# A change to a kernel

A Trainium2 kernel in raw Bass. Each change is traced through the code before it is run; then its result is given, and at the end why.

## The inputs

The reference program's inputs, by name, type and shape:

~~~text
L0_attn_x: float32 [16, 256, 256]
L0_attn_nu_log: float32 [32]
L0_attn_theta_log: float32 [32]
L0_attn_B_re: float32 [32, 256]
L0_attn_B_im: float32 [32, 256]
L0_attn_C_re: float32 [256, 32]
L0_attn_C_im: float32 [256, 32]
L0_attn_D: float32 [256]
L0_ffn_proj1: float32 [1024, 256]
L0_ffn_proj1_bias: float32 [1024]
L0_ffn_proj2: float32 [256, 1024]
L0_ffn_proj2_bias: float32 [256]
L0_ffn_gate_w: float32 [256, 8]
L1_attn_Wq: float32 [256, 3072]
L1_attn_Wkv_a: float32 [256, 128]
L1_attn_kv_norm_w: float32 [64]
L1_attn_Wkv_b: float32 [64, 4096]
L1_attn_Wo: float32 [2048, 256]
L1_ffn_base_w: float32 [256, 256]
L1_ffn_base_b: float32 [256]
L1_ffn_router_w: float32 [8, 256]
L1_ffn_router_b: float32 [8]
L1_ffn_lora_A: float32 [8, 256, 16]
L1_ffn_lora_B: float32 [8, 16, 256]
~~~

## The kernel

This version passes the check below. Parts that the changes do not touch are left out, as marked.

~~~python
from contextlib import ExitStack
import numpy as np
import concourse.bass as bass
from concourse import mybir
F32 = mybir.dt.float32
F32R = mybir.dt.float32r
I32 = mybir.dt.int32
ALU = mybir.AluOpType
ACT = mybir.ActivationFunctionType
AX = mybir.AxisListType
NB = 16
T = 256
D = 256
NH = 16
NT = NB * T // 128
NC = NB // 2
# ... lines 17 to 21 left out
class Program:
# ... lines 23 to 26 left out
        self.count = {}
        self.sems = {}
    def put(self, engine, name, waits, *instructions):
        step = 16 if engine == "D" else 1
        key = f"{name}_{engine}"
        if key not in self.sems:
            self.sems[key] = self.ctx.enter_context(self.nc.semaphore(key))
            self.count[key] = 0
        self.count[key] += step
        self.queue[engine].append((list(waits), instructions, key, step))
        return key, self.count[key]
    def run(self, engine, e):
        seen = {}
        for waits, instructions, key, step in self.queue[engine]:
# ... lines 41 to 47 left out
class Ring:
    def __init__(self, buffers):
        self.buffers = buffers
        self.readers = [[] for _ in buffers]
        self.n = 0
    def take(self):
        i = self.n % len(self.buffers)
        self.n += 1
        assert self.readers[i] is not None, "taken again before its readers were named"
        r, self.readers[i] = self.readers[i], None
        return i, self.buffers[i], r
    def free(self, i, *readers):
        self.readers[i] = list(readers)
class Turns:
    def __init__(self, count, first):
        self.count = count
# ... lines 64 to 70 stand in the diff
          baset, lorab, loraa, routert, out):
    ctx = ExitStack()
    with ctx:
        p = Program(nc, ctx)
        put = p.put
        def sb(name, shape, dt=F32, where=ctx):
            return where.enter_context(nc.sbuf_tensor(name, shape, dt))
        X = sb("X", [128, NT, D])
        CONST = sb("CONST", [128, 128 + 256 + 128 + 2])
# ... lines 80 to 84 left out
        sgn = CONST[:, 512:513]
        sgnc = CONST[:, 513:514]
        VEC = sb("VEC", [128, OFF_END])
        rope_c = sb("rope_c", [128, 2, 2, 32])
        rope_s = sb("rope_s", [128, 2, 2, 32])
# ... lines 90 to 96 left out
        stage = [sb(f"stage{i}", [128, 2048], F32, l0) for i in range(3)]
        stk = sb("stk", [128, 2, 512], F32, l0)
        w1h = sb("w1h", [128, 2, 1024], F32R, l0)
        w1l = sb("w1l", [128, 2, 1024], F32R, l0)
        w2h = sb("w2h", [128, 8, D], F32R, l0)
        w2l = sb("w2l", [128, 8, D], F32R, l0)
        bh = sb("bh", [128, 2, 128], F32R, l0)
        bl = sb("bl", [128, 2, 128], F32R, l0)
        B1 = sb("B1", [128, 8], F32, l0)
        RR = sb("RR", [128, D], F32, l0)
# ... lines 107 to 113 left out
        tsn = sb("tsn", [128, T], F32, l0)
        tci = sb("tci", [128, T], F32, l0)
        tsi = sb("tsi", [128, T], F32, l0)
        g1 = sb("g1", [128, T], F32, l0)
        g2 = sb("g2", [128, T], F32, l0)
        gs = sb("gs", [128, T], F32, l0)
        Z = [sb(f"Z{i}", [128, T], F32, l0) for i in range(2)]
        z0 = sb("z0", [128, 4, D], F32, l0)
        th0 = sb("th0", [128, 2, D], F32, l0)
        par = sb("par", [128, 64], F32, l0)
        pari = sb("pari", [128, 4], I32, l0)
        st0 = sb("st0", [128, 4, 6], F32, l0)
        mv0 = sb("mv0", [128, 4, 2], F32, l0)
        rs0 = sb("rs0", [128, 5, 4], F32, l0)
# ... lines 128 to 133 stand in the diff
        q2b = [sb(f"q2b{i}", [128, 4, 2, 32], F32, l1) for i in range(3)]
        SM = [sb(f"SM{i}", [128, 512], F32, l1) for i in range(3)]
        PP = [sb(f"PP{i}", [128, 512], F32, l1) for i in range(4)]
# ... lines 137 to 163 stand in the diff
            return put("D", name, waits, lambda e: e.dma_start(dst, src))
        d_x = [None] * NC
# ... lines 166 to 180 stand in the diff
            load_x(c)
        def split(waits, src, hi, lo, name):
            a = put("S", name + "h", waits, lambda e: e.activation(hi, src, ACT.Copy))
            b = put("V", name + "l", [*waits, a],
                    lambda e: e.tensor_tensor(lo, src, hi.bitcast(F32), ALU.subtract))
            return a, b
        def drain(steps):
            for _ in steps:
                pass
        def rsqrt(waits, v, eps, name, t, ti):
            half, y, a = t[:, 0, :], t[:, 4, :], t[:, 1, :]
            c = put("V", name, waits, lambda e: e.tensor_scalar(half, v, eps, None, ALU.add))
            c = put("V", name, [c], lambda e: e.tensor_scalar(
                ti, half.bitcast(I32), -0.5, 1597463007.0, ALU.mult, ALU.add))
            src = ti.bitcast(F32)
            yield
            for n in range(4):
                dst = y if n == 3 else t[:, 2 + n % 2, :]
                c = put("V", name, [c], lambda e, s=src: e.tensor_tensor(a, s, s, ALU.mult))
                c = put("V", name, [c], lambda e: e.tensor_tensor(a, a, half, ALU.mult))
                yield
                c = put("V", name, [c], lambda e: e.tensor_scalar(a, a, -0.5, 1.5, ALU.mult, ALU.add))
                c = put("V", name, [c], lambda e, s=src, d=dst: e.tensor_tensor(d, s, a, ALU.mult))
                src = dst
                yield
            return c
        def col(i, n=1):
            return par[:, i:i + n]
        def vp(c, f):
            return put("V", "par", c, f)
        def ts(dst, src, a, b, o1, o2=ALU.bypass):
            return lambda e: e.tensor_scalar(dst, src, a, b, o1, o2)
        def tt(dst, a, b, o):
            return lambda e: e.tensor_tensor(dst, a, b, o)
        MAGIC = 12582912.0
        LN2_HI, LN2_LO = 0.693145751953125, 1.42860682030941723212e-6
        INV_LN2 = 1.4426950408889634
        def exact_exp(c, src, dst, n, base):
            k, r, q, w = (col(base + n * i, n) for i in range(4))
            c = vp([*c], ts(r, src, -87.0, 88.0, ALU.max, ALU.min))
            c = vp([c], ts(k, r, INV_LN2, MAGIC, ALU.mult, ALU.add))
# ... lines 222 to 309 stand in the diff
        k_xn = [None] * NC
        k_xt = [None] * NC
        turned = [None] * NC
        def l0_norm(c):
            q = c % 2
            w = [d_x[c]]
            a = put("V", "bn", w + ([k_xn[c - 1]] if c else []),
                    *[lambda e, i=i: e.bn_stats(st0[:, i, :], X[:, 4 * c + i, :]) for i in range(4)])
            a = put("V", "bn", [a], *[lambda e, i=i: e.bn_aggr(mv0[:, i, :], st0[:, i, :]) for i in range(4)])
            yield
            a = yield from rsqrt([a], mv0[:, :, 1], LN_EPS, "ln0", rs0, ri0[:, :])
            k_xn[c] = put("V", "xn", [a, *xn_r[q]], *[
                lambda e, i=i: e.tensor_scalar(xn[q][:, i, :], X[:, 4 * c + i, :], mv0[:, i, 0:1],
                                               rs0[:, 4, i:i + 1], ALU.subtract, ALU.mult)
                for i in range(4)])
        def l0_turn(c, k):
            q = c % 2
            i, bk, free = tbank.take()
            t = put("T", "tx", [k_xn[c], d_const, *free], *[
                lambda e, j=j: e.transpose(bk[:, 128 * j:128 * j + 128],
                                           xn[q][:, j, 128 * k:128 * k + 128], ident) for j in range(4)])
            h, l = split([t, *xt_r[q]], bk[:, :], xh[q][:, k, :], xl[q][:, k, :], "xt")
            tbank.free(i, h, l)
            k_xt[c] = [h, l]
            turned[c] = [t]
        def three(dst, wh, wl, mh, ml, first, last, skip=False):
# ... lines 336 to 342 left out
        g_prev = []
        def l0_scan(c):
            nonlocal g_prev
            q = c % 2
            i, bk, free = ubank.take()
            m = []
            for k in range(2):
                m += three(bk[:, :], bh[:, k, :], bl[:, k, :], xh[q][:, k, :], xl[q][:, k, :], k == 0, k == 1)
            u = put("T", "bu", [*k_b, *k_xt[c], *free], *m)
            ks = []
# ... lines 353 to 365 stand in the diff
                r = slice(64 * b, 64 * b + 64)
                w = [a, *z_r[b]]
                put("V", "rot", w, lambda e, r=r, b=b: e.tensor_tensor(
                    Z[b][0:64, :], gs[r, :], tc[r, :], ALU.mult))
                zs.append(put("V", "rot", [], lambda e, r=r, b=b: e.tensor_tensor(
                    Z[b][64:128, :], gs[r, :], tsn[r, :], ALU.mult)))
            g_prev = [zs[-1]]
# ... lines 373 to 376 left out
        def l0_y(c, b):
# ... lines 378 to 385 left out
            g = put("G", "dx", [k_xn[c], d_vec, *turned[c]], lambda e: e.tensor_tensor(
                s0[:, 2 * b:2 * b + 2, :], s0[:, 2 * b:2 * b + 2, :], db, ALU.mult))
            v = put("V", "sy", [y, g], lambda e: e.tensor_tensor(
                s0[:, 2 * b:2 * b + 2, :], bk[:, :].rearrange("p (a d) -> p a d", a=2),
                s0[:, 2 * b:2 * b + 2, :], ALU.add))
# ... lines 391 to 397 left out
        def l0_up(c, hb):
            q = c % 2
            i, bk, free = fbank.take()
            m = []
            sl = slice(128 * hb, 128 * hb + 128)
# ... lines 403 to 409 stand in the diff
                hs[v][:, :], bk[:, :], ACT.Gelu, bias=B1[:, hb:hb + 1]))
            fbank.free(i, g)
            a, b = split([g, *h_r[r]], hs[v][:, :], hh[r][:, :], hl[r][:, :], "hs")
            hs_r[v] = [a, b]
            k_h[(c, hb)] = (r, a, b)
            return t
        z_free = []
        def l0_down(c, hb):
            nonlocal z_free
            r, a, b = k_h[(c, hb)]
            m = []
            for t in range(4):
                dst = obank[t // 2][:, 256 * (t % 2):256 * (t % 2) + 256]
                sl = slice(128 * t, 128 * t + 128)
# ... lines 424 to 430 stand in the diff
        def l0_out(c, t):
            nonlocal z_free, th_prev
            z_free = []
            s0 = xn[c % 2]
            for b in range(2):
                sl = slice(2 * b, 2 * b + 2)
                bb = VEC[:, OFF_B2:OFF_B2 + D].unsqueeze(1).broadcast_to([128, 2, D])
                z = put("V", "z0", [t, d_vec, *z_prev[b]], lambda e, b=b, sl=sl: e.tensor_tensor(
                    z0[:, sl, :], obank[b][:, :].rearrange("p (a d) -> p a d", a=2), bb, ALU.add))
                z_free.append(z)
            for b in range(2):
                sl = slice(2 * b, 2 * b + 2)
                xs = slice(4 * c + 2 * b, 4 * c + 2 * b + 2)
                th = put("S", "th0", [z_free[b], *th_prev], lambda e, sl=sl: e.activation(
                    th0[:, :, :], z0[:, sl, :], ACT.Tanh, scale=0.5))
                a = put("V", "x1", [th], lambda e, sl=sl: e.scalar_tensor_tensor(
                    z0[:, sl, :], th0[:, :, :], 1.0, z0[:, sl, :], ALU.add, ALU.mult))
                th_prev = [a]
                a = put("V", "x1", [a, s_tok[b]], lambda e, sl=sl: e.tensor_tensor(
                    s0[:, sl, :], s0[:, sl, :], z0[:, sl, :], ALU.mult))
                a = put("V", "x1", [a], lambda e, sl=sl, xs=xs: e.scalar_tensor_tensor(
                    X[:, xs, :], s0[:, sl, :], 0.5, X[:, xs, :], ALU.mult, ALU.add))
# ... lines 453 to 462 stand in the diff
            a = put("S", "wr", [d_wqr], lambda e: e.activation(
                wq_hi[:, :, :, 64:128], src, ACT.Copy, scale=-SCALE))
            b = put("V", "wr", [a], lambda e: e.scalar_tensor_tensor(
                wq_lo[:, :, :, 64:128], src, -SCALE, wq_hi[:, :, :, 64:128].bitcast(F32),
                ALU.mult, ALU.subtract))
            free2[2] = [a, b]
# ... lines 469 to 484 left out
            b = put("V", "wn", [t, a], lambda e: e.scalar_tensor_tensor(
                lo, src, -SCALE, hi.bitcast(F32), ALU.mult, ALU.subtract))
# ... lines 487 to 524 left out
        def rope_tables():
            toks = []
            for q in range(2):
                for j in range(2):
                    toks.append(put("G", "rt", [d_const], lambda e, q=q, j=j: e.tensor_copy(
                        rope_c[:, q, j, :], cosT[q])))
                    toks.append(put("G", "rt", [], lambda e, q=q, j=j: e.tensor_scalar(
                        rope_s[:, q, j, :], sinT[q], 1.0 if j == 0 else -1.0, 1.0, ALU.mult, ALU.mult)))
            return toks[-1]
        k_rt = rope_tables()
        fill = {
            (1, 1): w_rope,
            (1, 3): lambda: (load_nope(0), load_nope(1), load_m()),
            (2, 4): lambda: w_nope(0, 0), (2, 6): lambda: w_nope(0, 1),
            (3, 1): lambda: w_nope(1, 0), (3, 3): lambda: w_nope(1, 1),
            (3, 4): w_m,
            (3, 5): lambda: (load_o(0), load_o(1)),
# ... lines 542 to 610 stand in the diff
                                       for i in range(2)])
            yield
            a = yield from rsqrt([a], mv1[:, :, 1], LN_EPS, "ln1", rs1, ri1[:, :])
            k = put("V", "yn", [a, *r_yn.readers(b)], *[
                lambda e, i=i: e.tensor_scalar(yn[q][:, i, :], X[:, 2 * b + i, :], mv1[:, i, 0:1],
                                               rs1[:, 4, i:i + 1], ALU.subtract, ALU.mult)
                for i in range(2)])
            r_ln.free(b, k)
            B[b] = {"yn": k, "qt": {}}
        def l1_turn(b):
            q = b % 2
            i, bk, free = tb.take()
            t = put("T", "ty", [B[b]["yn"], *free], *[
                lambda e, k=k, j=j: e.transpose(bk[:, 256 * k + 128 * j:256 * k + 128 * j + 128],
                                                yn[q][:, j, 128 * k:128 * k + 128], ident)
                for k in range(2) for j in range(2)])
            src = bk[:, :].rearrange("p (k n) -> p k n", k=2)
            hi, lo = yh[b % 3][:, :, :], yl[b % 3][:, :, :]
            h = put("S", "yth", [t, *r_yx.readers(b)], lambda e: e.activation(hi, src, ACT.Copy))
            r_yn.free(b, t)
            def low():
                l = put("V", "ytl", [t, h, *r_yx.readers(b)],
                        lambda e: e.tensor_tensor(lo, src, hi.bitcast(F32), ALU.subtract))
                tb.free(i, h, l)
                B[b]["yt"] = [h, l]
            later(low)
        def l1_misc(b, t):
            nonlocal bs_free
            q = b % 2
            sl = slice(128 * t, 128 * t + 128)
# ... lines 641 to 646 left out
            c_ = put("S", "mi", [a, *r_mlt.readers(b)], lambda e: e.activation(
# ... lines 648 to 650 left out
            for k in range(2):
                m += three(bsk[:, 256 * t:256 * t + 256], yh[b % 3][:, k, sl], yl[b % 3][:, k, sl],
                           wm_hi[:, k, 264:520], wm_lo[:, k, 264:520], t == 0 and k == 0, False,
                           skip=True)
            put("T", "ba", bs_free if t == 0 else [], *m)
            B[b][("mi", t)] = c_
        def vk(c, f, name="kv"):
            return put("V", name, c, f)
        def l1_kv(b):
            q = b % 2
# ... lines 661 to 672 stand in the diff
            a = vk([a], lambda e: e.tensor_reduce(lv[:, 0, :], sq[:, :, :], AX.X, ALU.add))
            a = vk([a], lambda e: e.tensor_scalar(lv[:, 1, :], lv[:, 0, :], 1.0 / 64, None, ALU.mult))
            yield
            a = yield from rsqrt([a], lv[:, 1, :], RMS_EPS, "rms", rs2, ri2[:, :])
            kw = VEC[:, OFF_KW:OFF_KW + 64]
            a = put("V", "kvw", [a, *r_kv.readers(b)], *[
                lambda e, t=t: e.scalar_tensor_tensor(KV[b % 4][:, t, 0:64], ML[:, t, 0:64],
                                                      rs2[:, 4, t:t + 1], kw, ALU.mult, ALU.mult)
# ... lines 681 to 692 left out
        def l1_gate(b):
            w = [B[b][("mi", 0)], B[b][("mi", 1)], *r_mlt.readers(b)]
            L, E1, K1, L2, E2, SG, CT_ = (lg[:, i, :, :] for i in range(7))
            n = "gt"
            def bc(v):
                return v.unsqueeze(2).broadcast_to([128, 2, 8])
            def first_of(c, src, top, hot):
                c = vk(c, lambda e: e.tensor_reduce(top, src, AX.X, ALU.max), n)
                c = vk([c], lambda e: e.tensor_tensor(hot, src, bc(top), ALU.is_equal), n)
                yield
                c = vk([c], lambda e: e.tensor_tensor(hot, hot, ramp, ALU.mult), n)
                c = vk([c], lambda e: e.tensor_reduce(lv[:, 4, :], hot, AX.X, ALU.max), n)
                yield
# ... lines 706 to 712 stand in the diff
            c_ = vk([c_], lambda e: e.tensor_tensor(E1, E1, E2, ALU.add), n)
            c_ = vk([c_], lambda e: e.tensor_tensor(L2, L, bc(lv[:, 2, :]), ALU.subtract), n)
            yield
            yield
            c_ = put("S", "gt", [c_], lambda e: e.activation(L2, L2, ACT.Exp))
            for _ in range(6):
                yield
            c_ = vk([c_], lambda e: e.tensor_tensor(E1, E1, L2, ALU.mult), n)
            c_ = vk([c_], lambda e: e.tensor_reduce(lv[:, 5, :], E1, AX.X, ALU.add), n)
            yield
            c_ = vk([c_], lambda e: e.reciprocal(lv[:, 6, :], lv[:, 5, :]), n)
            c_ = vk([c_], lambda e: e.scalar_tensor_tensor(E1, E1, 2.0, bc(lv[:, 6, :]), ALU.mult, ALU.mult), n)
            yield
            c_ = vk([c_], lambda e, t=0: e.tensor_tensor(
# ... lines 727 to 729 left out
            c_ = vk([c_], lambda e: e.tensor_tensor(
# ... lines 731 to 744 left out
        def l1_lora(b):
# ... lines 746 to 753 left out
            z = put("V", "z1", [m, *r_z.readers(b)], lambda e: e.tensor_tensor(
                z1[q][:, :, :], bsk[:, :].rearrange("p (t d) -> p t d", t=2), bb, ALU.add))
            bs_free = [z]
            th = put("S", "th1", [z, *r_w.readers(b)], lambda e: e.activation(
# ... lines 758 to 763 left out
        def l1_q(b, t, g):
            q = b % 2
            sl = slice(128 * t, 128 * t + 128)
# ... lines 767 to 795 left out
        def l1_qt(b, t, g):
            q = b % 2
            n, Q, c1, c3 = B[b][("q", t, g)]
            i, bk, free = tb.take()
            tr = put("T", "tq", [c1, c3, *free], *[
                lambda e, j=j: e.transpose(bk[:, 128 * j:128 * j + 128], Q[:, j, :], ident)
                for j in range(4)])
            qk.free(n, tr)
            e_ = copy(flip(g), "qt", [tr, *r_qt.readers(b)],
                      QT[q][:, t, 4 * g:4 * g + 4, :].rearrange("p h n -> p (h n)"), bk[:, :])
            tb.free(i, e_)
            B[b]["qt"][(t, g)] = e_
        def pair(pi):
            if pi < 2:
# ... lines 810 to 818 stand in the diff
            hd = heads[hf]
            nk = 128 * (qt + 1)
            i, bk, free = sbk.take()
            w = [B[b]["qt"][(qt, h // 4)] for h in hd]
            s = put("T", "s", [B[b]["kt"], *w, *free], *[
                lambda e, j=j, h=h: e.matmul(bk[:, nk * j:nk * j + nk], QT[q][:, qt, h, :],
                                             KT[b % 3][:, 0:nk], start=True, stop=True)
# ... lines 826 to 874 left out
        def l1_pv(b, pi):
# ... lines 876 to 879 left out
            first = pi < 2 or pi % 2 == 0
# ... lines 881 to 895 left out
            if pi < 2 or pi % 2 == 1:
                H = heads[0][0] // 8
                e_ = copy("S" if H else "V", "ot", [m, *r_ot[qt].readers(b)], oT[qt][:, H, :], obk[:, :])
                ob_free = [e_]
# ... lines 900 to 903 left out
        def l1_out(b, qt):
# ... lines 905 to 910 left out
            r_ot[qt].free(b, m)
            a = put("V", "o", [m, B[b]["w"], *r_fo[qt].readers(b)], lambda e: e.tensor_tensor(
                pr[qt][:, :], bk[:, 0:256], w1b[b % 3][:, qt, :], ALU.mult))
            pj.free(i, a)
            f = put("V", "o", [a], lambda e: e.scalar_tensor_tensor(
                fo[qt][:, :], pr[qt][:, :], 0.5, X[:, 2 * b + qt, :], ALU.mult, ALU.add))
            if qt == 1:
                r_w.free(b, f)
            n = 2 * b + qt
# ... lines 920 to 932 stand in the diff
        def start_step():
# ... lines 934 to 961 stand in the diff
            start_step()
            if n < total:
                if m == 0 and nxt < NB:
                    threads.append((l1_gate(nxt), 6))
                if m == 1 and far < NB:
                    threads.append((l1_norm(far), 4))
                if m == 9 and far < NB:
                    threads.append((l1_kv(far), 6))
            for g, per in threads:
# ... lines 971 to 1001 left out
        def _(e):
            p.run("D", e)
            for k in ("out0_D", "out1_D"):
                e.wait_ge(p.sems[k], p.count[k])
        @block.tensor
        def _(e):
            p.run("T", e)
        @block.vector
        def _(e):
            p.run("V", e)
        @block.scalar
        def _(e):
            p.run("S", e)
        @block.gpsimd
        def _(e):
# ... lines 1017 to 1033 left out
def kernel(**inputs):
# ... lines 1035 to 1048 left out
    nuth = np.stack([a["L0_attn_nu_log"], a["L0_attn_theta_log"]], axis=1)
    arrays = {
# ... lines 1051 to 1058 left out
        "nuth": np.tile(nuth, (4, 1)),
# ... lines 1060 to 1073 left out
    for name, v in arrays.items():
        v = np.ascontiguousarray(v)
        feeds[f"in_{name}"] = v
        args.append(nc.dram_tensor(f"in_{name}", v.shape, mybir.dt.from_np(v.dtype),
                                   kind="ExternalInput").ap())
    args.append(nc.dram_tensor("out_0", (128, NT * D), F32, kind="ExternalOutput").ap())
# ... lines 1080 to 1083 left out
~~~

## The check

Each version is built for the chip and then run in the instruction-level simulator with its race detector on. The run must end, and the outputs must be finite and agree with the reference within bounds. A version can fail by a data race, a semaphore race, a deadlock, NaN or inf, wrong values, a read of memory that it has not written, or a refusal by the build. The simulator fills memory that was never written with NaN and refuses most reads of bytes that still belong to an earlier tile.

## Change 1, to the kernel above

~~~diff
--- before.py
+++ after.py
@@ -64,7 +64,7 @@
         self.first = first
         self.named = {}
     def readers(self, n):
-        return self.first if n < self.count else self.named[n - self.count]
+        return self.first(n) if n < self.count else self.named[n - self.count]
     def free(self, n, *readers):
         self.named[n] = list(readers)
 def build(nc, x, consts, vecs, w1t, w2t, b1c, bt, ct, nuth, wqn, wkbt, wqr, wkva, wvbt, wo,
@@ -128,6 +128,30 @@
         ri0 = sb("ri0", [128, 4], I32, l0)
         l0.close()
         l1 = ExitStack()
+        yh = [sb(f"yh{i}", [128, 2, T], F32R, l1) for i in range(2)]
+        yl = [sb(f"yl{i}", [128, 2, T], F32R, l1) for i in range(2)]
+        yn = [sb(f"yn{i}", [128, 2, D], F32, l1) for i in range(2)]
+        ML = sb("ML", [128, 2, 264], F32, l1)
+        MT = sb("MT", [128, 2, 128], F32, l1)
+        KV = [sb(f"KV{i}", [128, 2, 128], F32, l1) for i in range(2)]
+        KT = [sb(f"KT{i}", [128, T], F32, l1) for i in range(2)]
+        kr = sb("kr", [128, 4, 2, 32], F32, l1)
+        sq = sb("sq", [128, 2, 64], F32, l1)
+        lg = sb("lg", [128, 12, 2, 8], F32, l1)
+        lv = sb("lv", [128, 10, 2], F32, l1)
+        st1 = sb("st1", [128, 2, 6], F32, l1)
+        mv1 = sb("mv1", [128, 2, 2], F32, l1)
+        rs1 = sb("rs1", [128, 5, 2], F32, l1)
+        rs2 = sb("rs2", [128, 5, 2], F32, l1)
+        ri1 = sb("ri1", [128, 2], I32, l1)
+        ri2 = sb("ri2", [128, 2], I32, l1)
+        fo = [sb(f"fo{i}", [128, D], F32, l1) for i in range(2)]
+        pr = [sb(f"pr{i}", [128, D], F32, l1) for i in range(2)]
+        z1 = [sb(f"z1{i}", [128, 2, D], F32, l1) for i in range(1)]
+        yh.append(sb("yh2", [128, 2, T], F32R, l1))
+        yl.append(sb("yl2", [128, 2, T], F32R, l1))
+        KV += [sb(f"KV{i}", [128, 2, 128], F32, l1) for i in range(2, 4)]
+        KT.append(sb("KT2", [128, T], F32, l1))
         QT = [sb(f"QT{i}", [128, 2, NH, 128], F32, l1) for i in range(2)]
         QK = [sb(f"QK{i}", [128, 4, 128], F32, l1) for i in range(3)]
         q1b = [sb(f"q1b{i}", [128, 4, 2, 32], F32, l1) for i in range(3)]
@@ -137,27 +161,8 @@
         PT = [sb(f"PT{i}", [128, 512], F32, l1) for i in range(4)]
         st_b = [sb(f"stb{i}", [128, 3, 4], F32, l1) for i in range(4)]
         oT = [sb(f"oT{i}", [128, 2, 512], F32, l1) for i in range(2)]
-        yn = [sb(f"yn{i}", [128, 2, D], F32, l1) for i in range(2)]
-        yh = [sb(f"yh{i}", [128, 2, T], F32R, l1) for i in range(3)]
-        yl = [sb(f"yl{i}", [128, 2, T], F32R, l1) for i in range(3)]
-        KV = [sb(f"KV{i}", [128, 2, 128], F32, l1) for i in range(4)]
-        KT = [sb(f"KT{i}", [128, T], F32, l1) for i in range(3)]
-        ML = sb("ML", [128, 2, 264], F32, l1)
-        MT = sb("MT", [128, 2, 128], F32, l1)
-        kr = sb("kr", [128, 4, 2, 2, 32], F32, l1)
-        sq = sb("sq", [128, 2, 64], F32, l1)
-        lg = sb("lg", [128, 12, 2, 8], F32, l1)
-        lv = sb("lv", [128, 10, 2], F32, l1)
-        st1 = sb("st1", [128, 2, 6], F32, l1)
-        mv1 = sb("mv1", [128, 2, 2], F32, l1)
-        rs1 = sb("rs1", [128, 5, 2], F32, l1)
-        rs2 = sb("rs2", [128, 5, 2], F32, l1)
-        ri1 = sb("ri1", [128, 2], I32, l1)
-        ri2 = sb("ri2", [128, 2], I32, l1)
-        z1 = [sb(f"z1{i}", [128, 2, D], F32, l1) for i in range(2)]
+        z1.append(sb("z11", [128, 2, D], F32, l1))
         w1b = [sb(f"w1b{i}", [128, 2, D], F32, l1) for i in range(3)]
-        fo = [sb(f"fo{i}", [128, D], F32, l1) for i in range(2)]
-        pr = [sb(f"pr{i}", [128, D], F32, l1) for i in range(2)]
         l1.close()
         bank = [ctx.enter_context(nc.psum_tensor(f"bank{i}", [128, 512], F32)) for i in range(8)]
         def load(name, dst, src, waits=()):
@@ -166,15 +171,15 @@
         def load_x(c):
             d_x[c] = load(f"x{c}", X[:, 4 * c:4 * c + 4, :].rearrange("p a b -> p (a b)"),
                           x[:, 4 * c * D:(4 * c + 4) * D])
+        d_nuth = load("nuth", par[:, 0:2], nuth)
         load_x(0)
         d_const = load("const", CONST[:, :], consts)
-        d_nuth = load("nuth", par[:, 0:2], nuth)
         d_w1 = load("w1", stage[0][:, :], w1t)
+        d_b1 = load("b1", B1[:, :], b1c)
+        d_w2 = load("w2", stage[1][:, :], w2t)
         d_bt = load("bt", stk[:, 0, 0:256], bt)
-        d_b1 = load("b1", B1[:, :], b1c)
+        d_ct = load("ct", RR[:, :], ct)
         d_vec = load("vec", VEC[:, :], vecs)
-        d_ct = load("ct", RR[:, :], ct)
-        d_w2 = load("w2", stage[1][:, :], w2t)
         load_x(1)
         d_wqr = load("wqr", stage[2][:, :], wqr)
         for c in range(2, NC):
@@ -222,88 +227,103 @@
             c = vp([c], ts(k, k, MAGIC, None, ALU.subtract))
             c = vp([c], ts(w, k, LN2_HI, None, ALU.mult))
             c = vp([c], tt(r, r, w, ALU.subtract))
+            yield
             c = vp([c], ts(w, k, LN2_LO, None, ALU.mult))
             c = vp([c], tt(r, r, w, ALU.subtract))
+            yield
             c = vp([c], ts(q, r, 1.0 / 5040, 1.0 / 720, ALU.mult, ALU.add))
             for f in (1.0 / 120, 1.0 / 24, 1.0 / 6, 0.5, 1.0, 1.0):
                 c = vp([c], tt(q, q, r, ALU.mult))
                 c = vp([c], ts(q, q, f, None, ALU.add))
+                yield
             c = vp([c], ts(pari[:, 0:n], k, 8388608.0, 1065353216.0, ALU.mult, ALU.add))
             return vp([c], tt(dst, q, pari[:, 0:n].bitcast(F32), ALU.mult))
-        nu, en, theta = col(0), col(2), col(3)
-        c = exact_exp([d_nuth], col(0, 2), col(2, 2), 2, 8)
-        c = vp([c], ts(col(4), en, 1.0, -1.0, ALU.add, ALU.mult))
-        c = exact_exp([c], col(4), col(5), 1, 8)
-        mag = col(5)
-        c = vp([c], ts(col(7), col(4), -87.0, None, ALU.is_gt))
-        c = vp([c], tt(mag, mag, col(7), ALU.mult))
-        c = vp([c], tt(col(6), mag, mag, ALU.mult))
-        c = vp([c], ts(col(6), col(6), -1.0, 1.0, ALU.mult, ALU.add))
-        gt = par[:, 16:21].unsqueeze(2)
-        got = []
-        def keep(steps):
-            got.append((yield from steps))
-        drain(keep(rsqrt([c], col(6), 0.0, "par", gt, pari[:, 0:1])))
-        c = got.pop()
-        c = vp([c], tt(col(6), col(6), par[:, 20:21], ALU.mult))
-        gamma = col(6)
-        c = vp([c], ts(col(24), theta, 0.15915494309189535, MAGIC, ALU.mult, ALU.add))
-        c = vp([c], ts(col(24), col(24), MAGIC, None, ALU.subtract))
-        c = vp([c], ts(col(25), theta, 0.0, None, ALU.add))
-        for part in (6.28125, 0.0019340515136718750, 1.2556659146932927e-06):
-            c = vp([c], ts(col(26), col(24), part, None, ALU.mult))
-            c = vp([c], tt(col(25), col(25), col(26), ALU.subtract))
-        PI = 3.1415925
-        c = vp([c], ts(col(25), col(25), PI, -PI, ALU.min, ALU.max))
-        c = vp([c], ts(col(26), col(25), -1.0, None, ALU.mult))
-        c = vp([c], tt(col(26), col(25), col(26), ALU.max))
-        c = vp([c], ts(col(26), col(26), -1.0, 1.5707963267948966, ALU.mult, ALU.add))
-        c = put("S", "sin", [c], lambda e: e.activation(col(27, 2), col(25, 2), ACT.Sin))
-        ps, pc = col(27), col(28)
-        def unit(c, s, co):
-            c = vp([c], tt(col(30), s, s, ALU.mult))
-            c = vp([c], tt(col(31), co, co, ALU.mult))
-            c = vp([c], tt(col(30), col(30), col(31), ALU.add))
-            c = vp([c], ts(col(30), col(30), -0.5, 1.5, ALU.mult, ALU.add))
-            c = vp([c], tt(s, s, col(30), ALU.mult))
-            return vp([c], tt(co, co, col(30), ALU.mult))
-        c = unit(c, ps, pc)
-        c = vp([c], lambda e: e.memset(tc[:, 0:1], 1.0))
-        c = vp([c], lambda e: e.memset(tsn[:, 0:1], 0.0))
-        n = 1
-        while n < T:
-            def grow(c, n=n, ps=ps, pc=pc):
-                c = vp([c], lambda e: e.tensor_scalar(g1[:, 0:n], tsn[:, 0:n], ps, None, ALU.mult))
-                c = vp([c], lambda e: e.scalar_tensor_tensor(tc[:, n:2 * n], tc[:, 0:n], pc, g1[:, 0:n],
-                                                             ALU.mult, ALU.subtract))
-                c = vp([c], lambda e: e.tensor_scalar(g1[:, 0:n], tc[:, 0:n], ps, None, ALU.mult))
-                return vp([c], lambda e: e.scalar_tensor_tensor(tsn[:, n:2 * n], tsn[:, 0:n], pc,
-                                                                g1[:, 0:n], ALU.mult, ALU.add))
-            c = grow(c)
-            n *= 2
-            if n < T:
-                i = 32 + 2 * (n.bit_length() % 8)
-                ns, nc_ = col(i), col(i + 1)
-                c = vp([c], tt(ns, ps, pc, ALU.mult))
-                c = vp([c], ts(ns, ns, 2.0, None, ALU.mult))
-                c = vp([c], tt(nc_, ps, ps, ALU.mult))
-                c = vp([c], ts(nc_, nc_, -2.0, 1.0, ALU.mult, ALU.add))
-                c = unit(c, ns, nc_)
-                ps, pc = ns, nc_
-        c = vp([c], lambda e: e.tensor_scalar(tci[:, :], tc[:, :], gamma, None, ALU.mult))
-        c = vp([c, d_const], lambda e: e.tensor_scalar(tsi[:, :], tsn[:, :], gamma, sgn, ALU.mult, ALU.mult))
-        c = vp([c, d_ct], lambda e: e.tensor_scalar(RR[:, :], RR[:, :], sgnc, None, ALU.mult))
-        k_tab = c
+        k_tab = []
+        def tables():
+            nu, en, theta = col(0), col(2), col(3)
+            c = yield from exact_exp([d_nuth], col(0, 2), col(2, 2), 2, 8)
+            c = vp([c], ts(col(4), en, 1.0, -1.0, ALU.add, ALU.mult))
+            c = yield from exact_exp([c], col(4), col(5), 1, 8)
+            mag = col(5)
+            c = vp([c], ts(col(7), col(4), -87.0, None, ALU.is_gt))
+            c = vp([c], tt(mag, mag, col(7), ALU.mult))
+            c = vp([c], tt(col(6), mag, mag, ALU.mult))
+            c = vp([c], ts(col(6), col(6), -1.0, 1.0, ALU.mult, ALU.add))
+            gt = par[:, 16:21].unsqueeze(2)
+            c = yield from rsqrt([c], col(6), 0.0, "par", gt, pari[:, 0:1])
+            c = vp([c], tt(col(6), col(6), par[:, 20:21], ALU.mult))
+            gamma = col(6)
+            c = vp([c], ts(col(24), theta, 0.15915494309189535, MAGIC, ALU.mult, ALU.add))
+            c = vp([c], ts(col(24), col(24), MAGIC, None, ALU.subtract))
+            c = vp([c], ts(col(25), theta, 0.0, None, ALU.add))
+            for part in (6.28125, 0.0019340515136718750, 1.2556659146932927e-06):
+                c = vp([c], ts(col(26), col(24), part, None, ALU.mult))
+                c = vp([c], tt(col(25), col(25), col(26), ALU.subtract))
+                yield
+            PI = 3.1415925
+            c = vp([c], ts(col(25), col(25), PI, -PI, ALU.min, ALU.max))
+            c = vp([c], ts(col(26), col(25), -1.0, None, ALU.mult))
+            c = vp([c], tt(col(26), col(25), col(26), ALU.max))
+            c = vp([c], ts(col(26), col(26), -1.0, 1.5707963267948966, ALU.mult, ALU.add))
+            c = put("S", "sin", [c], lambda e: e.activation(col(27, 2), col(25, 2), ACT.Sin))
+            ps, pc = col(27), col(28)
+            def unit(c, s, co):
+                c = vp([c], tt(col(30), s, s, ALU.mult))
+                c = vp([c], tt(col(31), co, co, ALU.mult))
+                c = vp([c], tt(col(30), col(30), col(31), ALU.add))
+                c = vp([c], ts(col(30), col(30), -0.5, 1.5, ALU.mult, ALU.add))
+                c = vp([c], tt(s, s, col(30), ALU.mult))
+                return vp([c], tt(co, co, col(30), ALU.mult))
+            c = unit(c, ps, pc)
+            c = vp([c], lambda e: e.memset(tc[:, 0:1], 1.0))
+            c = vp([c], lambda e: e.memset(tsn[:, 0:1], 0.0))
+            n = 1
+            while n < T:
+                def grow(c, n=n, ps=ps, pc=pc):
+                    c = vp([c], lambda e: e.tensor_scalar(g1[:, 0:n], tsn[:, 0:n], ps, None, ALU.mult))
+                    c = vp([c], lambda e: e.scalar_tensor_tensor(tc[:, n:2 * n], tc[:, 0:n], pc, g1[:, 0:n],
+                                                                 ALU.mult, ALU.subtract))
+                    c = vp([c], lambda e: e.tensor_scalar(g1[:, 0:n], tc[:, 0:n], ps, None, ALU.mult))
+                    return vp([c], lambda e: e.scalar_tensor_tensor(tsn[:, n:2 * n], tsn[:, 0:n], pc,
+                                                                    g1[:, 0:n], ALU.mult, ALU.add))
+                c = grow(c)
+                yield
+                n *= 2
+                if n < T:
+                    i = 32 + 2 * (n.bit_length() % 8)
+                    ns, nc_ = col(i), col(i + 1)
+                    c = vp([c], tt(ns, ps, pc, ALU.mult))
+                    c = vp([c], ts(ns, ns, 2.0, None, ALU.mult))
+                    c = vp([c], tt(nc_, ps, ps, ALU.mult))
+                    c = vp([c], ts(nc_, nc_, -2.0, 1.0, ALU.mult, ALU.add))
+                    c = unit(c, ns, nc_)
+                    yield
+                    ps, pc = ns, nc_
+            c = vp([c], lambda e: e.tensor_scalar(tci[:, :], tc[:, :], gamma, None, ALU.mult))
+            c = vp([c, d_const], lambda e: e.tensor_scalar(tsi[:, :], tsn[:, :], gamma, sgn, ALU.mult, ALU.mult))
+            c = vp([c, d_ct], lambda e: e.tensor_scalar(RR[:, :], RR[:, :], sgnc, None, ALU.mult))
+            k_tab.append(c)
         st3 = stage[0][:, :].rearrange("p (k n) -> p k n", k=2)
-        k_w1 = split([d_w1], st3, w1h[:, :, :], w1l[:, :, :], "w1s")
-        k_b = split([d_bt], stk[:, 0, 0:256].rearrange("p (k n) -> p k n", k=2), bh[:, :, :], bl[:, :, :], "bs")
         st8 = stage[1][:, :].rearrange("p (k n) -> p k n", k=8)
-        k_w2 = split([d_w2], st8, w2h[:, :, :], w2l[:, :, :], "w2s")
+        k_w1, k_w2, k_b = [], [], []
+        free2 = {i: [] for i in range(3)}
+        free_stk = {0: [], 1: []}
+        def weights_1(n):
+            sl = slice(512 * n, 512 * n + 512)
+            k_w1.append(split([d_w1], st3[:, :, sl], w1h[:, :, sl], w1l[:, :, sl], "w1s"))
+            free2[0] = list(k_w1[-1])
+        def weights_2(n):
+            sl = slice(4 * n, 4 * n + 4)
+            k_w2.append(split([d_w2], st8[:, sl, :], w2h[:, sl, :], w2l[:, sl, :], "w2s"))
+            free2[1] = list(k_w2[-1])
+        def weights_b():
+            k_b.extend(split([d_bt], stk[:, 0, 0:256].rearrange("p (k n) -> p k n", k=2),
+                             bh[:, :, :], bl[:, :, :], "bs"))
+            free_stk[0] = list(k_b)
         tbank = Ring([bank[0]])
         fbank = Ring([bank[1], bank[2]])
         obank = [bank[3], bank[4]]
-        ubank = Ring([bank[5]])
-        ybank = Ring([bank[6]])
+        ubank = ybank = Ring([bank[5]])
         wbank = Ring([bank[7]])
         xn_r = [[], []]
         xt_r = [[], []]
@@ -353,13 +373,13 @@
             for b in range(2):
                 r = slice(64 * b, 64 * b + 64)
                 s = slice(256 * b, 256 * b + 256)
-                ks.append(put("V", "rot", [u, k_tab, *g_prev], lambda e, r=r, s=s: e.tensor_tensor(
+                ks.append(put("V", "rot", [u, *k_tab, *g_prev], lambda e, r=r, s=s: e.tensor_tensor(
                     g1[r, :], bk[0:64, s], tci[r, :], ALU.mult)))
                 ks.append(put("V", "rot", [], lambda e, r=r, s=s: e.tensor_tensor(
                     g2[r, :], bk[64:128, s], tsi[r, :], ALU.mult)))
             ubank.free(i, ks[-1])
             a = put("V", "rot", [ks[-1]], lambda e: e.tensor_tensor(g1[:, :], g1[:, :], g2[:, :], ALU.add))
-            a = put("V", "rot", [a], lambda e: e.tensor_tensor_scan(gs[:, :], mag.broadcast_to([128, T]), g1[:, :], 0.0,
+            a = put("V", "rot", [a], lambda e: e.tensor_tensor_scan(gs[:, :], par[:, 5:6].broadcast_to([128, T]), g1[:, :], 0.0,
                                                                     ALU.mult, ALU.add))
             zs = []
             for b in range(2):
@@ -403,7 +423,7 @@
             for k in range(2):
                 m += three(bk[:, :], w1h[:, k, sl], w1l[:, k, sl], xh[q][:, k, :], xl[q][:, k, :],
                            k == 0, k == 1)
-            t = put("T", "f1", [*k_w1, *k_xt[c], *free], *m)
+            t = put("T", "f1", [*k_w1[hb // 4], *k_xt[c], *free], *m)
             r, v = hn[0] % 3, hn[0] % 2
             hn[0] += 1
             g = put("S", "gelu", [t, d_b1, *hs_r[v]], lambda e: e.activation(
@@ -424,7 +444,7 @@
                 first = hb == 0 and t % 2 == 0
                 m += three(dst, hh[r][:, sl], hl[r][:, sl], w2h[:, hb, :], w2l[:, hb, :],
                            first, hb == 7, skip=True)
-            t = put("T", "f2", [a, b, *k_w2, *(z_free if hb == 0 else [])], *m)
+            t = put("T", "f2", [a, b, *k_w2[hb // 4], *(z_free if hb == 0 else [])], *m)
             h_r[r] = [t]
             return t
         x1_k = [None] * NC
@@ -453,10 +473,6 @@
                 z_prev[b] = [a]
             x1_k[c] = a
             xn_r[c % 2] = [a]
-        free2 = {i: [] for i in range(3)}
-        free2[0] = list(k_w1)
-        free2[1] = list(k_w2)
-        free_stk = {0: list(k_b), 1: []}
         k_w = {}
         def w_rope():
             src = stage[2][:, :].rearrange("p (k h n) -> p k h n", k=2, h=NH)
@@ -542,69 +558,36 @@
             (5, 1): lambda: w_o(0, 0), (5, 4): lambda: w_o(0, 1),
             (6, 1): lambda: w_o(1, 0), (6, 4): lambda: w_o(1, 1),
         }
-        drain(l0_norm(0))
-        l0_turn(0, 0)
-        l0_turn(0, 1)
-        l0_scan(0)
-        for c in range(NC):
-            for hb in range(9):
-                if hb < 8:
-                    t = l0_up(c, hb)
-                    if hb == 7:
-                        last_up = t
-                if hb == 0:
-                    norm = l0_norm(c + 1) if c + 1 < NC else iter(())
-                for _ in range(4 if hb < 4 else 0):
-                    next(norm, None)
-                if hb == 1:
-                    l0_y(c, 0)
-                if hb == 3:
-                    l0_y(c, 1)
-                if c + 1 < NC:
-                    if hb == 4:
-                        l0_turn(c + 1, 0)
-                    if hb == 5:
-                        l0_turn(c + 1, 1)
-                    if hb == 7:
-                        l0_scan(c + 1)
-                if hb >= 1:
-                    d = l0_down(c, hb - 1)
-                if (c, hb) in fill:
-                    fill[(c, hb)]()
-            xt_r[c % 2] = [last_up]
-            l0_out(c, d)
-        end0 = [x1_k[NC - 1], ("f2_T", p.count["f2_T"]), ("hsl_V", p.count["hsl_V"]),
-                ("hsh_S", p.count["hsh_S"]), ("th0_S", p.count["th0_S"]), ("dx_G", p.count["dx_G"]),
-                ("y_T", p.count["y_T"]), ("wo_T", p.count["wo_T"]), ("wo_S", p.count["wo_S"]),
-                ("wml_V", p.count["wml_V"]), ("wmh_S", p.count["wmh_S"])]
-        pj = Ring([bank[1], bank[2]])
-        tb = Ring([bank[0], bank[7]])
-        sbk = Ring([bank[5], bank[6]])
-        bsk, obk = bank[3], bank[4]
-        for r_ in (pj, tb, sbk):
-            for i in range(len(r_.buffers)):
-                r_.free(i, *end0)
-        bs_free, ob_free = [*end0], [*end0]
+        end0, endw = [], []
+        tb = pj = wbank
+        sbk = Ring([bank[3], bank[5]])
+        obk, bsk = bank[4], bank[6]
+        bs_free, ob_free = [], end0
         qk = Ring(list(zip(QK, q1b, q2b)))
         sm, pp, pt = Ring(SM), Ring(PP), Ring(PT)
-        for r_ in (qk, sm, pp, pt):
+        st_ring = Ring(st_b)
+        for r_ in (sbk, qk, sm, pp, pt, st_ring):
             for i in range(len(r_.buffers)):
-                r_.free(i, *end0)
+                r_.readers[i] = end0
         B = {}
+        k_ramp = []
+        ramp = lg[:, 11, :, :]
         def flip(n):
             return "S" if n % 2 == 0 else "V"
         def copy(eng, name, waits, dst, src):
             if eng == "S":
                 return put("S", name, waits, lambda e: e.activation(dst, src, ACT.Copy))
             return put("V", name, waits, lambda e: e.tensor_copy(dst, src))
-        r_yn, r_qt, r_z = (Turns(2, end0) for _ in range(3))
-        r_kt, r_yx, r_w = (Turns(3, end0) for _ in range(3))
-        r_kv = Turns(4, end0)
-        r_mlt, r_mt, r_ln = (Turns(1, end0) for _ in range(3))
-        r_ot, r_fo = [Turns(1, end0) for _ in range(2)], [Turns(1, end0) for _ in range(2)]
+        r_qt, r_z = (Turns(2, lambda n: end0) for _ in range(2))
+        r_w = Turns(3, lambda n: end0)
+        r_kt, r_yx = (Turns(3, lambda n: endw if n < 2 else end0) for _ in range(2))
+        r_kv = Turns(4, lambda n: endw if n < 2 else end0)
+        r_yn = Turns(2, lambda n: endw)
+        r_mlt, r_mt, r_ln = (Turns(1, lambda n: endw) for _ in range(3))
+        r_ot, r_fo = ([Turns(1, lambda n: end0) for _ in range(2)] for _ in range(2))
         def l1_norm(b):
             q = b % 2
-            a = put("V", "bn1", [x1_k[b // 2], *end0, *r_ln.readers(b)],
+            a = put("V", "bn1", [x1_k[b // 2], *r_ln.readers(b)],
                     *[lambda e, i=i: e.bn_stats(st1[:, i, :], X[:, 2 * b + i, :]) for i in range(2)])
             yield
             a = put("V", "bn1", [a], *[lambda e, i=i: e.bn_aggr(mv1[:, i, :], st1[:, i, :])
@@ -661,12 +644,12 @@
             w = [B[b][("mi", 0)], B[b][("mi", 1)]]
             r = ML[:, :, 64:128].rearrange("p t (j n) -> p t j n", j=2)
             g = put("G", "kr", [*w, k_rt, *r_mlt.readers(b)], lambda e: e.tensor_tensor(
-                kr[:, 0:2, 0, :, :], r, rope_c[:, :, :, :], ALU.mult))
+                kr[:, 0:2, :, :], r, rope_c[:, :, :, :], ALU.mult))
             g = put("G", "kr", [g], lambda e: e.tensor_tensor(
-                kr[:, 2:4, 0, :, :], r, rope_s[:, :, :, :], ALU.mult))
+                kr[:, 2:4, :, :], r, rope_s[:, :, :, :], ALU.mult))
             gg = put("G", "kr", [g, *r_kv.readers(b)], *[
-                lambda e, j=j: e.tensor_tensor(KV[b % 4][:, :, 64 + 32 * j:96 + 32 * j], kr[:, 0:2, 0, j, :],
-                                               kr[:, 2:4, 0, 1 - j, :], ALU.add) for j in range(2)])
+                lambda e, j=j: e.tensor_tensor(KV[b % 4][:, :, 64 + 32 * j:96 + 32 * j], kr[:, 0:2, j, :],
+                                               kr[:, 2:4, 1 - j, :], ALU.add) for j in range(2)])
             cl = ML[:, :, 0:64]
             a = vk(w, lambda e: e.tensor_tensor(sq[:, :, :], cl, cl, ALU.mult))
             yield
@@ -706,7 +689,7 @@
                 return vk([c], lambda e: e.tensor_tensor(hot, ramp, bc(lv[:, 4, :]), ALU.is_equal), n)
             rb = VEC[:, OFF_RB:OFF_RB + 8].unsqueeze(1).broadcast_to([128, 2, 8])
             c_ = vk(w, lambda e: e.tensor_tensor(L, ML[:, :, 256:264], rb, ALU.add), n)
-            c_ = yield from first_of([c_, k_ramp], L, lv[:, 2, :], E1)
+            c_ = yield from first_of([c_, *k_ramp], L, lv[:, 2, :], E1)
             c_ = vk([c_], lambda e: e.scalar_tensor_tensor(L2, E1, -3e38, L, ALU.mult, ALU.add), n)
             yield
             c_ = yield from first_of([c_], L2, lv[:, 3, :], E2)
@@ -810,9 +793,6 @@
                 return 0, [[8 * pi + i for i in range(4)], [8 * pi + 4 + i for i in range(4)]]
             hgrp, two = (pi - 2) // 2, (pi - 2) % 2
             return 1, [[8 * hgrp + 4 * hf + 2 * two + i for i in range(2)] for hf in range(2)]
-        st_ring = Ring(st_b)
-        for i in range(4):
-            st_ring.free(i, *end0)
         def l1_s(b, pi, hf):
             q = b % 2
             qt, heads = pair(pi)
@@ -920,13 +900,6 @@
             d = put("D", f"out{qt}", [f], lambda e: e.dma_start(out[:, n * D:(n + 1) * D], fo[qt][:, :]))
             r_fo[qt].free(b, d)
             d_out.append(d)
-        def ramp_make():
-            c_ = []
-            for j in range(8):
-                c_.append(put("G", "ra", end0, lambda e, j=j: e.memset(lg[:, 11, :, j:j + 1], 8.0 - j)))
-            return c_[-1]
-        k_ramp = ramp_make()
-        ramp = lg[:, 11, :, :]
         waiting = []
         def later(f):
             waiting.append(f)
@@ -934,28 +907,103 @@
             now, waiting[:] = list(waiting), []
             for f in now:
                 f()
-        def at_once(*fs):
-            for f in fs:
-                f()
-                start_step()
-        drain(l1_norm(0))
-        at_once(lambda: l1_turn(0), lambda: l1_misc(0, 0), lambda: l1_misc(0, 1))
-        drain(l1_norm(1))
-        at_once(lambda: l1_q(0, 0, 0), lambda: l1_turn(1))
-        drain(l1_kv(0))
-        for u in range(1, 8):
-            l1_q(0, u // 4, u % 4)
-            l1_qt(0, (u - 1) // 4, (u - 1) % 4)
-        l1_qt(0, 1, 3)
-        drain(l1_gate(0))
-        at_once(lambda: l1_lora(0), lambda: l1_misc(1, 0), lambda: l1_misc(1, 1))
-        drain(l1_kv(1))
+        make = tables()
+        norm = l0_norm(0)
+        for _ in range(20):
+            next(norm, None)
+            next(make, None)
+        drain(norm)
+        l0_turn(0, 0)
+        l0_turn(0, 1)
+        weights_1(0)
+        threads = []
+        for g in range(8 * NC + 2):
+            c, hb = g // 8, g % 8
+            start_step()
+            for th, per in threads:
+                for _ in range(per):
+                    next(th, None)
+            if g == 1:
+                weights_2(0)
+            if g == 2:
+                weights_1(1)
+            if g == 3:
+                weights_2(1)
+                weights_b()
+            if g < 8 * NC:
+                last_up = l0_up(c, hb)
+                if hb == 0:
+                    norm = l0_norm(c + 1) if c + 1 < NC else iter(())
+                for _ in range(3 if hb < 5 else 0):
+                    next(norm, None)
+                if c == 0 and hb < 4:
+                    for _ in range(9):
+                        next(make, None)
+                if hb == 4:
+                    drain(make)
+                    l0_scan(c)
+                if hb == 6:
+                    l0_y(c, 0)
+                if hb == 7:
+                    l0_y(c, 1)
+                    xt_r[c % 2] = [last_up]
+                if c + 1 < NC:
+                    if hb == 6:
+                        l0_turn(c + 1, 0)
+                    if hb == 7:
+                        l0_turn(c + 1, 1)
+            if g >= 2:
+                d = l0_down((g - 2) // 8, (g - 2) % 8)
+                if (g - 2) % 8 == 7:
+                    l0_out((g - 2) // 8, d)
+            if (c, hb) in fill:
+                fill[(c, hb)]()
+            e = g - 8 * (NC - 1)
+            if e == 0:
+                endw += [("wo_T", p.count["wo_T"]), ("wml_V", p.count["wml_V"]),
+                         ("wmh_S", p.count["wmh_S"])]
+                k_ramp += [put("G", "ra", endw, lambda e, j=j: e.memset(lg[:, 11, :, j:j + 1], 8.0 - j))
+                           for j in range(8)]
+                threads = [(l1_norm(0), 6)]
+            if e == 3:
+                l1_turn(0)
+                threads = [(l1_norm(1), 4)]
+            if e == 5:
+                l1_misc(0, 0)
+            if e == 6:
+                l1_misc(0, 1)
+            if e == 7:
+                threads.append((l1_kv(0), 6))
+            if e == 8:
+                l1_turn(1)
+        end0 += [x1_k[NC - 1], ("f2_T", p.count["f2_T"]), ("hsl_V", p.count["hsl_V"]),
+                 ("hsh_S", p.count["hsh_S"]), ("th0_S", p.count["th0_S"]), ("dx_G", p.count["dx_G"])]
+        for th, per in threads:
+            drain(th)
+        pj, tb = Ring([bank[1], bank[2]]), Ring([bank[0], bank[7]])
+        pj.readers = [end0, end0]
+        tb.readers = [end0, wbank.readers[0]]
+        gate = l1_gate(0)
+        for u in range(9):
+            start_step()
+            if u < 8:
+                l1_q(0, u // 4, u % 4)
+            for _ in range(4):
+                next(gate, None)
+            if u >= 1:
+                l1_qt(0, (u - 1) // 4, (u - 1) % 4)
+            if u == 7:
+                drain(gate)
+        l1_lora(0)
+        l1_misc(1, 0)
+        start_step()
+        l1_misc(1, 1)
+        threads = [(l1_kv(1), 4)]
         Q_AT = {0: 0, 1: 1, 2: 2, 3: 3, 4: 4, 7: 5, 8: 6, 9: 7}
         QT_AT = {1: 0, 2: 1, 3: 2, 4: 3, 5: 4, 8: 5, 9: 6, 10: 7}
         units = [(b, pi, hf) for b in range(NB) for pi in range(6) for hf in range(2)]
         LAG_T, LAG_V, LAG_O = 3, 5, 7
         total = len(units)
-        threads = []
         for n in range(total + LAG_O + 1):
             now, m = n // 12, n % 12
             nxt, far = now + 1, now + 2
~~~

### Trace

1. Hunks in order.
- `Turns.readers` calls `self.first(n)` instead of returning a list.
- The l1 SBUF list is reordered, so other l1 tiles lie over the l0 tiles; `kr` loses a dimension; `z1`, `yh`, `yl`, `KV` and `KT` are built in two parts.
- Loads are reordered.
- The table maths becomes the generator `tables()` and `k_tab` a list; weight splits become `weights_1/2/b`; `ubank` and `ybank` share bank 5.
- `l0_scan` uses `*k_tab` and `par[:, 5:6]`; `k_w1` and `k_w2` are indexed by half.
- `free2` and `free_stk` move up.
- The l0 schedule goes; `end0` and `endw` are filled later; rings, `Turns` and banks are reassigned (`bsk` is bank 6, `tb = pj = wbank` at first).
- `kr` indices and `k_ramp` change; `st_ring` and the ramp move.
- A new 66-step loop has layer 1 starting in its tail, then a new l1 prologue.

2. Overlay bytes from the l1 base, which is also the l0 base. l0 starts with three stages of 8192 (0..24576), then `stk` to 28672. In l1, `yh` ends at 4096, `yl` at 8192, `yn` at 12288, ML at 14400, MT at 15424, two KV at 17472, two KT at 19520, `kr` at 20544, `sq` at 21056, `lg` at 21824, and the small tiles up to `ri2` at 22184. So everything used early lies inside the stages. `fo`, `pr`, `z1`, `yh2` and later tiles run past 24576, and their `Turns` give `end0`.

3. Does `endw` cover every stage reader? It is filled at `e == 0`, g = 56. The last fill is (6,4), g = 52. `wo_T` follows every earlier T access. `wmh_S` and `wml_V` come from `w_m` at (3,4), after `w_nope(1,1)` at (3,3), `w_rope` and the layer 0 weight splits. The Trainium skill's PSUM page says the ScalarE and VectorE queues are strict FIFO and that matmuls complete in order, so these last tokens stand for the earlier readers. The body of `w_o` is left out, but the printed `wo_T` token ends its T work. A stage load is consumed by work in front of these tokens.

4. Which early l1 writes carry `endw`? `l1_norm(0)` via `r_ln`, `yn` via `r_yn`, yh/yl 0 and 1 via `r_yx` (n < 2), ML and `kr` via `r_mlt`, the ramp directly. `sq` waits on the `mi` tokens, which follow `yt`, which follows `endw`. KV and KT use n < 2. Nothing printed that runs before `end0` is filled asks for it: batch 2 and later come in the main loop.

5. Dropped waits: `end0` loses `y_T`, `wo_T`, `wo_S`, `wml_V`, `wmh_S`. `f2_T` at g = 65 is later than `y_T` and `wo_T`; `th0_S` of the last `l0_out` is later than `wo_S` and `wmh_S`; `x1_k[7]` is later than `wml_V`. Queue order replaces each of them.

6. `end0` is filled in place by `+=`, and rings hold the same list. Is any of those rings taken while it is empty? `sbk`, `qk`, `sm`, `pp`, `pt` and `st_ring` serve attention, which starts after the fill. `bs_free` starts empty, yet bank 6 has no layer 0 user now that `ybank` is bank 5, so nothing needs waiting for.

7. Layer 0 pipeline, first trips. g=0: `l0_up(0,0)` needs `k_w1[0]`, made before the loop. `weights_2(0)` at g=1 precedes `l0_down(0,0)` at g=2. `weights_1(1)` at g=2 precedes hb=4; `weights_2(1)` at g=3 precedes the down of hb=4 at g=6. Slices agree: columns 512n for hb//4 = n, and k rows 4n. `free2[0]`, `free2[1]` and `free_stk[0]` are set by g=3, before `load_nope` and `load_m` at g=11.

8. `hh` has slot g%3. `l0_up(g)` overwrites what `l0_down` of g−3 read, issued at step g−1, with `h_r[r] = [t]` already named. For `obank`, `l0_out(c-1)` runs at 8c+1 and the down of hb=0 at 8c+2 waits `z_free`.

9. `xn` reuse: `l0_norm(c+1)` has 10 yields; at three nexts per step its final put is the 11th, at hb=3. `xn_r` from `l0_out(c-1)` was set at hb=1, so the put sees it. `xt_r` is set at hb=7 from `last_up`, while the turn into that slot comes at hb=6 of the next chunk. The scan, at hb=4, precedes that `last_up` on T.

10. Tables: yields are 8+8+9+3+15 = 43; 20 nexts beforehand and 36 in hb 0..3 exceed that, and `drain(make)` stands before `l0_scan(0)` anyway. `k_tab` then holds one token, and `k_b` was extended at g=3. `grow` binds `n`, `ps`, `pc` as defaults, so deferred lambdas keep their values. `par` column 5 is the old `mag`, and the later columns 24 to 47 miss it.

11. Shared bank 5: scan at hb=4 takes and frees by `ks[-1]`; y at hb 6 and 7. The free in `l0_y` is in left-out lines; the earlier one-buffer `ybank` was taken again for each call, so the free is named there. `s_tok` from hb 6/7 is read by `l0_out` at the next hb=1, before being replaced.

12. Tail with one `wbank`. `l1_norm(0)` has 11 yields; 6 nexts at e=1 and 6 at e=2 finish it before `l1_turn(0)` at e=3. `low` frees the bank at the next `start_step`, e=4, before `l1_misc(0,0)` at e=5. `l1_norm(1)` gets 12 nexts over e=4..6, so `yn` exists for `l1_turn(1)` at e=8; its `low` runs at e=9.

13. Could rebinding `tb` or reading `wbank.readers[0]` meet None? Only if `l1_kv` defers its free. Those lines are left out, but the old prologue drained `l1_kv(0)` and then made seven `l1_qt` and seven `l1_q` calls on two-buffer rings without `start_step`; a deferred free there would have hit the assertion. So the value is a named list.

14. New banks: `pj` on 1 and 2 and bank 0 wait `end0`, whose `hsh_S` and `hsl_V` follow the gelu and xt readers. Bank 3 was last read by z0, bank 5 by `sy`, both ahead of `x1_k[7]` on V. Bank 7 waits its own readers.

15. Prologue end: `l1_lora(0)` renames `bs_free` at once, before `l1_misc(1,0)`. `l1_kv(1)` now runs in the main loop at four nexts per step, beside `l1_gate(1)`; `lv` slots 0-1 and 2-6 are disjoint in printed lines, and kv stands first in the list, reaching `kvw` by n=2. KT 1 is needed at n=12. The tail of the gate is left out.

16. `kr[:, 0:2, :, :]` is [128,2,2,32], matching `r` and `rope_c`; the operands of `gg` are [128,2,32]. Every put waits on tokens already put, so no cycle can form.

17. Weighing up: no fault follows from printed lines. The riskiest access is the early yh/ML write over the stages while layer 0 still runs; `endw`, through `r_yx` and `r_mlt`, closes it together with FIFO order. The forecast is a pass, with some doubt left for the unprinted bodies.

Verdict before the run: it passes the check (chance of passing: 82 in 100).

### Result

The version passed the check.

## Why change 1 passed

A near version failed with a data race:

~~~text
PsumBankConflict: PSUM bank conflict (core 0): DVE READ(bank6) and the earlier PE WRITE(bank6) both use PSUM bank 6, partitions 0-31, and nothing orders them: the earlier instruction is PE instruction #1486 and engine DVE is only synchronized with PE instructions through #1474.
Prior Instruction I-2003 :  PE Matmult out=[dt.float32@bank6_set+256:[[512, 128], [1, 256]]] in=[dt.float32r@wm_hi_set+784:[[1040, 128], [1, 256]], dt.float32r@yh1_set+384:[[512, 128], [1, 128]]] start_tensor_calc=False stop_tensor_calc=False tile_size=(128, 128) tile_position=(0, 0)  update:S[ba_T]++1
[cut]
~~~

From that version to this one:

~~~diff
--- before.py
+++ after.py
@@ -995,6 +995,6 @@
             if u == 7:
                 drain(gate)
+        l1_lora(0)
         l1_misc(1, 0)
-        l1_lora(0)
         start_step()
         l1_misc(1, 1)
~~~

The tightest place is bank 6, the single `bsk`. Batch 0's sum lies there until `l1_lora(0)` reads it through `bsk[:, :].rearrange(...)` and sets `bs_free = [z]`. Batch 1 then writes the same bank. Its only wait is `bs_free if t == 0 else []`, so `t == 1` waits for nothing itself and relies on standing behind `t == 0` in the TensorE queue.

This version puts `l1_lora(0)` ahead of `l1_misc(1, 0)`, so the `t == 0` matmuls wait for `z`, and those of `t == 1` follow.

The near version swaps the two calls. `l1_misc(1, 0)` then takes the initial empty `bs_free`. The matmul in the message writes `bank6_set+256` from `yh1_set+384`, which is batch 1, `k` = 1, `t` = 1, and it updates `ba_T`. The DVE read, likely `z` of `l1_lora(0)`, is ordered only through PE #1474, while that write is #1486. By the code, batch 1's `t == 0` matmuls would also have entered the bank before batch 0 was read; wrong values from that were not run.

The waits come from the code, the missing order from the message. The PSUM page supplies the rule that two engines on one bank and quadrant must be ordered.

On a chip. No chip run of this version is shown, and a pass in the simulator leaves that open.

The trace in hindsight. Step 15 decided it: "`l1_lora(0)` renames `bs_free` at once, before `l1_misc(1,0)`". It did not mention that `t == 1` has an empty wait list and depends on queue order behind `t == 0`. Step 6 rightly found the empty initial `bs_free` harmless for batch 0.

Step 2 is false in "`fo`, `pr`, `z1`, `yh2` and later tiles run past 24576": from 22208, the two `fo` tiles take 2048 bytes and end at 24256, inside the stages. `pr` is the first to cross. `r_fo` still gives `end0`. "Their `Turns`" is also too wide: `pr` has none, but the put that first writes it waits on `r_fo`, and tiles such as `QK` and `SM` get `end0` through their rings. Step 13 undercounts: after `drain(l1_kv(0))` the old prologue made eight `l1_qt` calls, the eighth being `l1_qt(0, 1, 3)`; its argument still stands.

Steps 3, 5, 11 and 13 rest partly on left-out bodies (`w_o`, `w_m`, `l0_y`, `l1_kv`), and step 2 on an unprinted base. The pass settles their ordering doubts for the simulator only.

To carry over. When calls that share one PSUM accumulator through a rebound token such as `bs_free` are reordered, check which value each call captures when it is issued. Check too that a later put with an empty wait list stands in the same queue behind one that waits for the last reader.
